# A change to a kernel

A Trainium2 kernel in raw Bass. Each change is traced through the code before it is run; then its result is given, and at the end why.

## The inputs

From the reference program:

~~~python
kernel_name = 'mk_decoder_postln_d1_seqx_r4_a7d312'
~~~

The reference program's inputs, by name, type and shape:

~~~text
x: float32 [16, 128, 256]
ctx_1024: float32 [16, 128, 256]
L0_attn_A: float32 [64, 64]
L0_attn_Bw: float32 [64, 256]
L0_attn_Bb: float32 [64]
L0_attn_Cw: float32 [256, 64]
L0_attn_Cb: float32 [256]
L0_attn_Dw: float32 [256, 256]
L0_attn_Db: float32 [256]
L0_attn_W_ih: float32 [384, 256]
L0_attn_b_ih: float32 [384]
L0_attn_W_hh: float32 [384, 128]
L0_attn_b_hh: float32 [384]
L0_attn_proj_w: float32 [256, 128]
L0_attn_proj_b: float32 [256]
L0_attn_gate_w: float32 [2, 256]
L0_attn_gate_b: float32 [2]
L0_xattn_Wq: float32 [256, 256]
L0_xattn_Wk: float32 [256, 256]
L0_xattn_Wv: float32 [256, 256]
L0_ffn_gate_w: float32 [256, 8]
L0_ffn_gate_b: float32 [8]
L0_ffn_w1: float32 [8, 256, 1024]
L0_ffn_b1: float32 [8, 1024]
L0_ffn_w2: float32 [8, 1024, 256]
L0_ffn_b2: float32 [8, 256]
~~~

## The kernel

This version passes the check below. Parts that the changes do not touch are left out, as marked.

~~~python
from contextlib import ExitStack
import concourse.bass as bass
from concourse import mybir
F32 = mybir.dt.float32
U32 = mybir.dt.uint32
F16 = mybir.dt.float16
BF16 = mybir.dt.bfloat16
ALU = mybir.AluOpType
ACT = mybir.ActivationFunctionType
AX = mybir.AxisListType
B, N, D = 16, 128, 256
SSM, RNN = 64, 128
FF, E = 1024, 8
S = B * N
CAP = int(1.25 * S / E)
CT = -(-CAP // 128)
P = 128
ST = P // B
TILES = S // P
CH = 2 * ST
CHUNKS = N // CH
HD = D // P
# ... lines 23 to 26 left out
W_TOP = 2.0 ** 7
TINY = 1e-24
PAIRS = ((0, 0), (1, 0), (0, 1))
V_FIRST = (1, 3, 9, 11)
V_EARLY = len(V_FIRST)
V_SLOTS = (2, 4, 6, 7, 9, 11)
PIECES = ("k0", "k1", "k2", "k3", "k4", "k5", "v0", "v1", "k6", "v2", "k7", "v3", "v4", "v5", "v6", "v7")
HI_STEP = (1, 1, 2, 2, 3, 3, 4, 5, 5, 6, 8, 8, 9, 10, 12, 13)
LO_STEP = (2, 3, 4, 5, 6, 6, 7, 7, 8, 8, 9, 9, 10, 13, 13, 14)
RET_DOWN = 2.0 ** -8
PE_WARM = 6
CC = {}
_at = 0
for _name, _w in (("ident", P), ("cosq", N), ("sinq", N), ("cosk", N), ("sink", N), ("mask", N),
# ... lines 41 to 45 left out
def mk_decoder_kernel(nc, xtok, xT, ctxT, consts, AbE, BwT, CwE, DwT, W_ihT, b_rows, bsel, iota, W_hhT, projT,
                      gateT, gate_b, WqT, WkT, WvT, rgwT, rgb, w1, b1, w2, b2, out):
    x2_d = nc.dram_tensor("x2_d", (S, D), F32, kind="Internal").ap()
    ybuf = nc.dram_tensor("ybuf", (2 * S, D), F32, kind="Internal").ap()
    with ExitStack() as ctx:
        def sb(name, shape, dt=F32):
            return ctx.enter_context(nc.sbuf_tensor(name, shape, dt))
# ... lines 53 to 69 left out
        pw = sb("pw", [RNN, D])
        bz = sb("bz", [3 * 32, RNN + D])
        bzp = sb("bzp", [3 * 32, RNN + D], BF16)
        bzq = sb("bzq", [3 * 32, RNN + D], BF16)
        bst = sb("bst", [3 * 32, 512], F16)
        iota16 = sb("iota16", [P, P + E * CT], F16)
        ones16 = sb("ones16", [3 * 32, P], F16)
        gw = sb("gw", [P, HD, 2])
        gb = sb("gb", [P, 2])
        wq = sb("wq", [P, HD, D])
# ... lines 80 to 90 left out
        xfin_t = [sb(f"xfin_t{j}", [P, HD, P]) for j in range(2)]
        xres = [sb(f"xres{j}", [P, D]) for j in range(2)]
        hist = [sb(f"hist{j}", [RNN, ST * 2 * B]) for j in range(2)]
# ... lines 94 to 121 left out
        cq = sb("cq", [P, 2 * N])
        gxs = sb("gxs", [P, 2])
        s1a = sb("s1a", [P, D])
        s1b = sb("s1b", [P, D])
        st1 = sb("st1", [P, 6])
# ... lines 127 to 132 stand in the diff
        tm = sb("tm", [P, 4, 2 * P])
        wsq = tm[:, 0:HD, :]
        qr = sb("qr", [P, HD, 2 * P])
        qp = [sb(f"qp{i}", [P, HD, 2 * P], F16) for i in range(2)]
        ret = sb("ret", [P, B, CH])
        rp = [sb(f"rp{i}", [P, B, CH], F16) for i in range(2)]
# ... lines 139 to 141 left out
        mv2 = sb("mv2", [P, 2, 2])
        ve2 = sb("ve2", [P, 2])
        rs2 = sb("rs2", [P, 2])
        x2 = sb("x2", [P, TILES, D])
# ... lines 146 to 200 left out
        zero = sb("zero", [P, D])
# ... lines 202 to 207 left out
        bank = [ctx.enter_context(nc.psum_tensor(f"bank{i}", [P, 512], F32)) for i in range(8)]
        RZ = bank[0:2]
        NS = bank[2:4]
        FB = bank[4]
        QB = bank[5]
        TB = bank[6]
        SC = bank[7]
        NW = 2 * ST * B
        names = ("w_hh w_k w_v w_rec w_fin w_att w_late w_in w_sel pz_ready c_load ctx_load0 ctx_load1 ctx_load2 ctx_load3 xin0 xin1 xfin0 xfin1 xres0 xres1 "
# ... lines 217 to 225 stand in the diff
        def ev(ap):
            return ap.rearrange("p (c two) -> p c two", two=2)[:, :, 0]
        def od(ap):
            return ap.rearrange("p (c two) -> p c two", two=2)[:, :, 1]
        def k_products(i):
            return ktm if i % 2 == 0 else x2[:].rearrange("p k d -> p (k d)")[:, 0:2048].rearrange("p (a b) -> p a b", a=4)
# ... lines 232 to 241 left out
        def halves(bk):
            return bk[:, 0:2 * (P + E)].rearrange("p (h c) -> p h c", h=2)[:, :, 0:P]
# ... lines 244 to 249 left out
        def _(sp):
# ... lines 251 to 318 left out
            for r in range(3):
                sp.wait_ge(q[f"ost{r}"], 16 * len(range(r, CHUNKS, 3)))
        @block.gpsimd
        def _(pool):
            def rot_k(i):
                pool.wait_ge(q["k_mul"], 4 * (i + 1))
                t = k_products(i)
                pool.tensor_tensor(kT[:, 0, bass.ts(i, 512)], t[:, 0, :], t[:, 1, :], ALU.subtract).then_inc(q["k_rot"], 1)
                pool.tensor_tensor(kT[:, 1, bass.ts(i, 512)], t[:, 2, :], t[:, 3, :], ALU.add).then_inc(q["k_rot"], 1)
            def rstd(var, eps, out_, ready, done, scratch, n):
                pool.wait_ge(var, n)
                pool.tensor_tensor(scratch[0], scratch[1], epst[:, 0:scratch[0].shape[-1]], ALU.add).then_inc(eps, 1)
                pool.wait_ge(eps, n)
# ... lines 332 to 368 stand in the diff
            pool.wait_ge(q["init_v"], INIT_V)
# ... lines 370 to 385 stand in the diff
                w = slice(j * TILES, (j + 1) * TILES)
                pool.wait_ge(q["hi1_ready"], j + 1)
                pool.tensor_tensor(hit[:, w, :], hi1[:, w, :], con("tok").unsqueeze(2).to_broadcast([P, TILES, E * CT]),
# ... lines 389 to 393 left out
            pool.wait_ge(q["x2_st"], 16 * CHUNKS)
# ... lines 395 to 443 left out
        def _(act):
            def rec(g, j, s):
                t = CH * g + ST * j + s
                act.wait_ge(q["rz_ready"], t + 1)
                nc.scalar.activation(od(rzb[:]), RZ[j][:, s * 2 * B:(s + 1) * 2 * B], ACT.Sigmoid).then_inc(q["r_ready"], 1)
# ... lines 449 to 471 stand in the diff
            def w_square(i):
                if i == 0:
# ... lines 474 to 479 left out
                nc.scalar.activation(wsq, (wq, wk, wv)[i][:], ACT.Square, accum_out=sq[:, i:i + 1]).then_inc(q["wsqs"], 1)
            def v_out(b):
                act.wait_ge(q["v_mm"], b + 1)
                nc.scalar.copy(vt[:, b, :], v_bank(b)[:, 0:D]).then_inc(q["v_copy"], 1)
# ... lines 484 to 490 left out
            def high(piece):
                i = int(piece[1:])
                if piece[0] == "k":
                    act.wait_ge(q["k_rot"], i + 1)
                    dst, src, k = kp[0][:, i % 2, bass.ts(i // 2, 512)], kT[:, i % 2, bass.ts(i // 2, 512)], 1
                else:
# ... lines 497 to 517 stand in the diff
                        if 2 <= s < 10:
                            c_square(2 * s - 4)
# ... lines 520 to 526 stand in the diff
                        if s == 1:
                            act.wait_ge(q["scl_done"], 1)
                        for n, piece in enumerate(PIECES):
                            if HI_STEP[n] == s:
                                high(piece)
            act.dma_start(wih[:], W_ihT.rearrange("(h p) r -> p h r", p=P)).then_inc(q["w_in"], 16)
            act.dma_start(whh[:], W_hhT).then_inc(q["w_hh"], 16)
            act.dma_start(bst[:], bsel).then_inc(q["w_sel"], 16)
# ... lines 535 to 547 stand in the diff
                        act.wait_ge(q[f"w{p // 2 + 1}l{j}"], 16 * i + 16)
                    src = quarter(w1t[j], w2t[j], p)
                    if p > 1 or not (isinstance(e, int) and e == 0):
# ... lines 551 to 556 left out
            def w_high(e, j, p):
                if p == 0:
                    act.wait_ge(q["wscl_ready"], 4 * e + 1)
                nc.scalar.activation(quarter(w1p[j][0], w2p[j][0], p), quarter(w1t[j], w2t[j], p), ACT.Copy,
                                     scale=wscl[j][:, p // 2:p // 2 + 1]).then_inc(q["w_hi"], 1)
            def exponentials(part, a, b):
# ... lines 563 to 569 stand in the diff
            squares(0, 0, 0)
            exponentials(1, TILES - 4, TILES)
            squares(1, 1, 0)
            def rows_high(e, j):
                act.wait_ge(q["xtr_ready"], e + 1)
                for h in range(HD):
                    nc.scalar.copy(xp[j][0][:, h, :], bank[h][:, 0:CAP]).then_inc(q["xhi_ready"], 1)
            def hidden(e, j, f):
# ... lines 578 to 582 left out
                nc.scalar.activation(h32[:, f % 4, :], bank[2 + f % 4][:, 0:CAP], ACT.Relu,
                                     bias=b1s[j][:, f:f + 1]).then_inc(q["h32_ready"], 1)
            def expert(i, j):
# ... lines 586 to 599 left out
                for h in range(HD):
                    nc.scalar.activation(yT[:, h, :], bank[6 + h][:, 0:CAP], ACT.Identity, scale=wund[j][:],
                                         bias=b2t[:, bass.ds(e * HD + h, 1)]).then_inc(q["yT_ready"], 1)
# ... lines 603 to 610 left out
            def weighted(c):
                act.wait_ge(q[f"yl{c}"], 32)
                nc.scalar.activation(yg[c][:, 0, :], yg[c][:, 0, :], ACT.Copy, scale=wt[:, 0, 2 * c:2 * c + 1]).then_inc(q["c_w"], 1)
            weighted(0)
            weighted(1)
            for c in range(CHUNKS):
# ... lines 617 to 621 left out
                for i in range(2):
                    last = nc.scalar.activation(ot[c % 3][:, i, :], cb[(2 * c + i) % 4], ACT.Identity,
                                                bias=nm3[:, c, i:i + 1], scale=rs3[:, c, i:i + 1])
                last.then_inc(q["o_ready"], 1)
        @block.tensor
        def _(pe):
            def mm(out_, lhsT, rhs, start=True, stop=True):
# ... lines 629 to 634 stand in the diff
                mm(RZ[j][:, 0:NW], bzq[:, 0:RNN], bst[:, 0:NW], start, False)
                return mm(NS[j][:, 0:NW], bzq[:, 0:RNN], bst[:, NW:2 * NW], start, False)
            def in_half(j, h):
                for i in range(3):
                    if i < 2:
                        o = RZ[j][:, 0:NW].rearrange("p (s i b) -> p i s b", i=2, b=B)[:, i]
# ... lines 641 to 644 left out
            def in_b(j):
                in_half(j, 1).then_inc(q["in_done"], 1)
            def rec(g, j, s, first=False):
# ... lines 648 to 656 left out
                if first:
# ... lines 658 to 660 left out
                    mm(RZ[j][:, 3 * P:3 * P + 16], ones16[:], no[:, 0:16], False, False).then_inc(q["rz_ready"], 1)
                    mm(NS[j][:, NW:NW + 16], ones16[:], no[:, 0:16], False, False).then_inc(q["ns_ready"], 1)
# ... lines 663 to 669 left out
                pe.wait_ge(q["h2_done"], t + 1)
# ... lines 671 to 673 left out
            def fin_a(n, j):
                pe.wait_ge(q[f"xfin{j}"], 16 * ((n - j) // 2 + 1) if isinstance(n, int) else 8 * n + (16 - 8 * j))
                if not isinstance(n, int) or n >= 1:
# ... lines 677 to 689 stand in the diff
                    for h in range(HD):
                        last = mm(TB[:, h * 256 + j * P:h * 256 + (j + 1) * P], x1[j][:, h * P:(h + 1) * P], con("perm"))
                last.then_inc(q["x1tr_ready"], 1)
            def q_proj(c, o):
                if o == 0:
# ... lines 695 to 702 stand in the diff
                    pe.wait_ge(q["x2_ready"], 2 * c + 1)
                if part == 0:
                    pe.wait_ge(q["ql_ready"], 2 * c + 2)
                for b in range(part * B // 2, (part + 1) * B // 2):
                    for i, (x, y, h) in enumerate((x, y, h) for x, y in PAIRS for h in range(HD)):
                        last = mm(bk[:].rearrange("p (c x) -> p c x", c=2)[:, :, b * CH:(b + 1) * CH], kp[x][:, h, b * N:(b + 1) * N],
                                  twice(of_batch(qp[y][:, h, :], b)), i == 0, i == 5)
                if part == 1:
                    last.then_inc(q["sc_ready"], 1)
            def mix(c, part, drain=False):
                bk = (NS[1], RZ[1]) if drain else (QB, SC)
                if part == 0:
                    pe.wait_ge(q["rl_ready"], c + 1)
                for b in range(part * B // 2, (part + 1) * B // 2):
                    for h in range(HD):
                        for i, (x, y) in enumerate(PAIRS):
                            last = mm(bk[h][:].rearrange("p (c j b t) -> p c j b t", c=2, j=2, b=B)[:, :, :, b, :],
                                      vp[x][:, b, h * P:(h + 1) * P], twice(rp[y][:, b, :]), i == 0, i == 2)
                if part == 1:
                    last.then_inc(q["pv_ready"], 1)
            def back(c):
                pe.wait_ge(q["res_ready"], 2 * c + 2)
                for j, bk in enumerate((QB, SC)):
                    for h in range(HD):
                        last = mm(bk[:, h * P:h * P + P + E], sT[:, h, j * P:(j + 1) * P], rgi[:, h, :], h == 0, h == 1)
                last.then_inc(q["back_ready"], 1)
# ... lines 729 to 736 left out
            def v_mm(b):
# ... lines 738 to 741 left out
                elif b > 0:
                    pe.wait_ge(q["v_copy"], b if b < V_EARLY else b - 1)
                for h in range(HD):
                    last = mm(v_bank(b)[:, 0:D], ctxb[:, h, b * N:(b + 1) * N], wv[:, h, :], h == 0, h == 1)
                last.then_inc(q["v_mm"], 1)
            def sums():
# ... lines 748 to 761 stand in the diff
                        pe.wait_ge(q["wsplit"], 2)
# ... lines 763 to 802 stand in the diff
                            pe.wait_ge(q["w_k"], 16)
                        if s == 1:
# ... lines 805 to 807 left out
                        if s in V_FIRST:
# ... lines 809 to 815 stand in the diff
                        if s == 15:
                            pe.wait_ge(q["kv_lo"], 16)
            no = zero[:].bitcast(F16)[0:3 * 32, :]
# ... lines 819 to 826 left out
            in_b(0)
            pe.wait_ge(q["bsplit"], 4)
            pe.wait_ge(q["w_sel"], 32)
# ... lines 830 to 849 stand in the diff
            q_proj(c, 1)
            mix(c - 1, 1)
            scores(c, 0, True)
            scores(c, 1, True)
            back(c - 1)
            mix(c, 0, True)
            mix(c, 1, True)
            pe.wait_ge(q["x2_ready"], 2 * c + 1)
            back(c)
            pe.wait_ge(q["rt"], RT_CUM)
# ... lines 860 to 862 left out
            last.then_inc(q["rmm"], 1)
# ... lines 864 to 946 left out
        def _(dve):
            def rec(g, j, s):
# ... lines 949 to 952 left out
                nc.vector.tensor_tensor_scan(ub[:], rzb[:, 0:2 * B], NS[j][:, s * 32:s * 32 + 32], 0.0,
                                             ALU.mult, ALU.add).then_inc(q["npre_ready"], 1)
                nc.vector.tensor_scalar(ev(mb[:]), od(rzb[:, 2 * B:4 * B]), hneg[:, 0:1], hup[:, 0:1], ALU.mult, ALU.add)
                nc.vector.tensor_tensor(od(mb[:]), od(rzb[:, 2 * B:4 * B]), h_of(pj, ps), ALU.mult).then_inc(q["zh_ready"], 1)
# ... lines 957 to 961 left out
                nc.vector.tensor_tensor_scan(h1[:], nb[:], mb[:], 0.0, ALU.mult, ALU.add).then_inc(q["h1_done"], 1)
                nc.vector.tensor_tensor_scan(hist[j][:, s * 32:(s + 1) * 32], nb[:], mb[:], 0.0, ALU.mult, ALU.add).then_inc(q["hist_done"], 1)
                dve.wait_ge(q["hist_done"], t + 1)
                nc.vector.tensor_tensor(h2[:], h_of(j, s), od(h1[:]), ALU.subtract).then_inc(q["h2_done"], 1)
# ... lines 966 to 975 stand in the diff
                nc.vector.bn_stats(st1[:], s1b[:]).then_inc(q["stat1"], 1)
                dve.wait_ge(q["init_v"], INIT_V)
                dve.wait_ge(q["stat1"], n + 1)
                nc.vector.bn_aggr(mv1[:], st1[:]).then_inc(q["var1"], 1)
# ... lines 980 to 992 stand in the diff
                    nc.vector.tensor_tensor(qp[1][:, h, :], qr[:, h, :], qp[0][:, h, :], ALU.subtract).then_inc(q["ql_ready"], 1)
            def ret_low(c):
                dve.wait_ge(q["rh_ready"], c + 1)
                nc.vector.tensor_tensor(rp[1][:], ret[:], rp[0][:], ALU.subtract).then_inc(q["rl_ready"], 1)
            def decay(c, bk=SC):
                dve.wait_ge(q["sc_ready"], c + 1)
                m = con("mask")[:, bass.ts(c, CH)].unsqueeze(1).to_broadcast([P, B, CH])
                nc.vector.tensor_tensor(ret[:], bk[:, 0:B * CH].rearrange("p (b t) -> p b t", t=CH), m,
                                        ALU.mult).then_inc(q["ret_ready"], 1)
            def residual(c, h, bk=(QB, SC)):
                if h == 0:
                    dve.wait_ge(q["x1R_ready"], c + 1)
                    dve.wait_ge(q["pv_ready"], c + 1)
                nc.vector.scalar_tensor_tensor(sT[:, h, :], bk[h][:, 0:256], und[:, 2:3], x1R[:, h, :],
                                               ALU.mult, ALU.add).then_inc(q["res_ready"], 1)
            def stats_2(c):
                dve.wait_ge(q["back_ready"], c + 1)
                for i, bk in enumerate((QB, SC)):
                    for h in range(HD):
                        last = nc.vector.bn_stats(st2[:, i, h, :], halves(bk)[:, h, :])
                last.then_inc(q["stat2"], 1)
            def var_2(c):
                dve.wait_ge(q["init_v"], INIT_V)
                dve.wait_ge(q["stat2"], c + 1)
                for i in range(2):
                    last = nc.vector.bn_aggr(mv2[:, i, :], st2[:, i, :, :])
                last.then_inc(q["var2"], 1)
            def logits(c, j):
                if j == 0:
                    dve.wait_ge(q["rstd2"], c + 1)
                bk = (QB, SC)[j]
                nc.vector.scalar_tensor_tensor(lg[:, bass.ds(2 * c + j, 1), :].rearrange("p o e -> p (o e)"), bk[:, P:P + E], rs2[:, j:j + 1],
                                               rgbt[:], ALU.mult, ALU.add).then_inc(q["lg_ready"], 1)
            def norm_2(c, j):
                bk = (QB, SC)[j]
                nc.vector.tensor_scalar(x2[:, bass.ds(2 * c + j, 1), :].rearrange("p o (h d) -> p (o h) d", h=HD), halves(bk), mv2[:, j, 0:1],
                                        rs2[:, j:j + 1], ALU.subtract, ALU.mult).then_inc(q["x2_ready"], 1)
# ... lines 1030 to 1050 left out
                nc.vector.tensor_scalar(nrm[:], nrm[:], TINY, None, ALU.max).then_inc(q["nrm_done"], 1)
# ... lines 1052 to 1055 left out
            def tables():
                dve.wait_ge(q["scl_done"], 1)
                nc.vector.tensor_scalar(cq[:], cst[:, CC["cosq"][0]:CC["sinq"][1]], scl[:, 0:1], None, ALU.mult).then_inc(q["scl_done"], 1)
# ... lines 1059 to 1063 left out
            def low(n):
                i = int(PIECES[n][1:])
                dve.wait_ge(q["kv_hi"], n + 1)
                if PIECES[n][0] == "k":
                    w = bass.ts(i // 2, 512)
                    dst, src, first, k = kp[1][:, i % 2, w], kT[:, i % 2, w], kp[0][:, i % 2, w], 1
                else:
# ... lines 1071 to 1077 stand in the diff
                        if s == 0:
# ... lines 1079 to 1110 stand in the diff
                        if s == 10:
                            dve.wait_ge(q["w_fin"], 16 * 5)
# ... lines 1113 to 1119 stand in the diff
                            scales()
                        if s == 10:
                            tables()
                        for n in range(len(PIECES)):
                            if LO_STEP[n] == s:
                                low(n)
            nc.vector.memset(ones16[:], 1.0).then_inc(q["pz_ready"], 1)
            nc.vector.memset(zero[:], 0.0).then_inc(q["pz_ready"], 1)
            nc.vector.memset(rzb[:], 0.0).then_inc(q["init_v"], 1)
            nc.vector.memset(nb[:], 0.0).then_inc(q["init_v"], 1)
            nc.vector.memset(hist[1][:], 0.0).then_inc(q["init_v"], 1)
# ... lines 1131 to 1138 left out
            nc.vector.tensor_tensor(bzr, bz[:], bzp[:], ALU.subtract).then_inc(q["bsplit"], 1)
# ... lines 1140 to 1144 left out
            nc.vector.tensor_tensor(bzq[64:96, :], bzr[64:96, :], bzq[64:96, :], ALU.subtract).then_inc(q["bsplit"], 1)
# ... lines 1146 to 1155 left out
            nc.vector.scalar_tensor_tensor(whp[1][:], whh[:], hdown[:, 0:1], whp[0][:], ALU.mult, ALU.subtract).then_inc(q["wsplit"], 1)
            dve.wait_ge(q["init_p"], INIT_P)
            nc.vector.memset(h1[:], 0.0).then_inc(q["h1_done"], 1)
# ... lines 1159 to 1168 stand in the diff
            fuse(n, 1, 0)
            fuse(n, 1, 1)
            decay(c - 1)
            stats_1(n)
            norm_1(n, 1)
            step = [0]
            def then(ins):
                step[0] += 1
                ins.then_inc(q["rt"], 1)
                dve.wait_ge(q["rt"], step[0])
            def soften(a, b, part):
                def bk(ap):
                    return ap.unsqueeze(2).to_broadcast([P, b - a, E])
                t = slice(a, b)
                dve.wait_ge(q["lg_ready"], b)
# ... lines 1184 to 1186 left out
                dve.wait_ge(q["ract"], part + 1)
# ... lines 1188 to 1360 left out
def _constants():
# ... lines 1362 to 1372 left out
    scale = base[None, :].astype(np.float64) ** (pos[:, None] / 512.0)
# ... lines 1374 to 1446 left out
~~~

## The check

Each version is built for the chip and then run in the instruction-level simulator with its race detector on. The run must end, and the outputs must be finite and agree with the reference within bounds. A version can fail by a data race, a semaphore race, a deadlock, NaN or inf, wrong values, a read of memory that it has not written, or a refusal by the build. The simulator fills memory that was never written with NaN and refuses most reads of bytes that still belong to an earlier tile. The race detector takes semaphore waits and drains, with what follows from them, as order. Queue order serves between TensorE's matmuls and transposes, except in the row-tile case below; on another engine it does not order a compute instruction's write after an earlier compute instruction's read, whatever the distance. It also counts as data races, when nothing orders them, two engines on one PSUM bank and 32-partition quadrant, reads included; two matmuls from different row tiles of one tiling mode into one bank and quadrant; and two Pool instructions in which different Q7 cores both read or both write the same 16 partitions, the cores being counted from each operand's start partition. A wait on an engine's compute instruction covers its earlier compute instructions. Most reads of SBUF or PSUM bytes last written under another tensor's name are refused, padding included.

## Change 1, to the kernel above

~~~diff
--- before.py
+++ after.py
@@ -127,6 +127,10 @@
         mv1 = sb("mv1", [P, 2])
         ve1 = sb("ve1", [P, 1])
         rs1 = sb("rs1", [P, 1])
+        ng1 = sb("ng1", [P, 1])
+        nm1 = sb("nm1", [P, 1])
+        ng2 = sb("ng2", [P, 2])
+        nm2 = sb("nm2", [P, 2])
         x1 = [sb(f"x1_{j}", [P, D]) for j in range(2)]
         x1T = sb("x1T", [P, HD, 2 * P])
         x1R = sb("x1R", [P, HD, 2 * P])
@@ -217,9 +221,9 @@
                  "init_v init_p hscale wsplit pw_ready bsplit k_mm k_mul k_rot v_mm v_copy wsqs csqs nsum cguard nrm_done inv_done scl_done gcent "
                  "kv_hi kv_lo "
                  "in_done rz_ready ns_ready r_ready sg_ready npre_ready n_ready zh_ready h1_done hist_done h2_done hs_done "
-                 "fin_ready gx_ready fuse_a fuse_b stat1 var1 eps1 rstd1 x1_ready x1tr_ready x1T_ready x1R_ready "
+                 "gate_ready fin_ready gx_ready fuse_a fuse_b stat1 var1 eps1 neg1 pow1 rstd1 shift1 x1_ready x1tr_ready x1T_ready x1R_ready "
                  "q_ready qmul_ready qr_ready qh_ready ql_ready sc_ready ret_ready rh_ready rl_ready pv_ready res_ready back_ready "
-                 "stat2 var2 eps2 rstd2 lg_ready x2_ready rt ract rmm "
+                 "stat2 var2 eps2 neg2 rstd2 shift2 lg_ready x2_ready rt ract rmm "
                  "zrow x2_st hi_ready hi1_ready hit_ready ws_ready ix_ready imm imm_read gix_ready xe0 xe1 w1l0 w1l1 w2l0 w2l1 xtr_ready xhi_ready xlo_ready h_mm h32_ready h_hi h_lo y_mm wsq_ready wnsum wnrm_ready winv_ready wscl_ready w_hi w_lo yT_ready ytr_ready yt_ready yst0 yst1 "
                  "yl0 yl1 yl2 yl3 yl4 yl5 yl6 yl7 c_w c_even c_odd c_b stat3 var3 eps3 neg3 pow3 rstd3 o_ready ost0 ost1 ost2")
         q = {n: sem(n) for n in names.split()}
@@ -332,37 +336,52 @@
                 pool.tensor_tensor(out_, scratch[0], mhalf[:, 0:scratch[0].shape[-1]], ALU.pow).then_inc(done, 1)
             def rstd_1(n):
                 rstd(q["var1"], q["eps1"], rs1[:], None, q["rstd1"], (ve1[:], mv1[:, 1:2]), n + 1)
-            def rot_q(c):
-                for h, op in enumerate((ALU.subtract, ALU.add)):
-                    pool.wait_ge(q["qmul_ready"], 2 * c + h + 1)
-                    pool.tensor_tensor(qr[:, h, :], tm[:, 2 * h, :], tm[:, 2 * h + 1, :], op).then_inc(q["qr_ready"], 1)
-            def q_low(c):
-                for h in range(HD):
-                    pool.wait_ge(q["qh_ready"], 2 * c + h + 1)
-                    pool.tensor_tensor(qp[1][:, h, :], qr[:, h, :], qp[0][:, h, :], ALU.subtract).then_inc(q["ql_ready"], 1)
-            def ret_low(c):
-                pool.wait_ge(q["rh_ready"], c + 1)
-                pool.tensor_tensor(rp[1][:], ret[:], rp[0][:], ALU.subtract).then_inc(q["rl_ready"], 1)
+            def rot_q(c, h):
+                pool.wait_ge(q["qmul_ready"], 2 * c + 2)
+                op = (ALU.subtract, ALU.add)[h]
+                pool.tensor_tensor(qr[:, h, :], tm[:, 2 * h, :], tm[:, 2 * h + 1, :], op).then_inc(q["qr_ready"], 1)
+            def q_low(c, h):
+                pool.wait_ge(q["qh_ready"], 2 * c + h + 1)
+                pool.tensor_tensor(qp[1][:, h, :], qr[:, h, :], qp[0][:, h, :], ALU.subtract).then_inc(q["ql_ready"], 1)
             def rstd_2(c):
                 rstd(q["var2"], q["eps2"], rs2[:], None, q["rstd2"], (ve2[:], mv2[:, :, 1]), c + 1)
-            def iteration(g, A, M):
-                if A:
-                    rstd_1(2 * g - 2)
-                    if not M:
-                        rot_k(3)
-                    rstd_1(2 * g - 1)
-                if A and not M:
-                    for i in range(8):
-                        pool.dma_start(ybuf[i * 4 * P:(i + 1) * 4 * P, :].rearrange("(k p) d -> p k d", p=P),
-                                       zero[:].unsqueeze(1).to_broadcast([P, 4, D])).then_inc(q["zrow"], 16)
-                if M:
-                    ret_low(g - 2)
-                if A:
-                    rot_q(g - 1)
-                if M:
-                    rstd_2(g - 2)
-                if A:
-                    q_low(g - 1)
+            def shift_1(g):
+                pool.tensor_tensor(ng1[:], zero[:, 0:1], mv1[:, 0:1], ALU.subtract).then_inc(q["neg1"], 1)
+                pool.wait_ge(q["neg1"], g - 1)
+                pool.wait_ge(q["rstd1"], 2 * g - 1)
+                pool.tensor_tensor(nm1[:], ng1[:], rs1[:], ALU.mult).then_inc(q["shift1"], 1)
+            def shift_2(c):
+                pool.tensor_tensor(ng2[:], zero[:, 0:2], mv2[:, :, 0], ALU.subtract).then_inc(q["neg2"], 1)
+                pool.wait_ge(q["neg2"], c + 1)
+                pool.wait_ge(q["rstd2"], c + 1)
+                pool.tensor_tensor(nm2[:], ng2[:], rs2[:], ALU.mult).then_inc(q["shift2"], 1)
+            def behind(g, s):
+                pool.wait_ge(q["h2_done"], CH * g + s + 2)
+            def iteration(g):
+                rstd_1(2 * g - 2)
+                shift_1(g)
+                rstd_1(2 * g - 1)
+                behind(g, 11)
+                rot_q(g - 1, 0)
+                behind(g, 12)
+                rot_q(g - 1, 1)
+                behind(g, 13)
+                q_low(g - 1, 0)
+                rstd_2(g - 2)
+                shift_2(g - 2)
+                behind(g, 14)
+                q_low(g - 1, 1)
+            def second():
+                rstd_1(0)
+                rot_k(3)
+                rstd_1(1)
+                for i in range(8):
+                    pool.dma_start(ybuf[i * 4 * P:(i + 1) * 4 * P, :].rearrange("(k p) d -> p k d", p=P),
+                                   zero[:].unsqueeze(1).to_broadcast([P, 4, D])).then_inc(q["zrow"], 16)
+                for h in range(HD):
+                    rot_q(0, h)
+                for h in range(HD):
+                    q_low(0, h)
             pool.memset(ones[:], 1.0).then_inc(q["init_p"], 1)
             pool.memset(mhalf[:], -0.5).then_inc(q["init_p"], 1)
             pool.memset(epst[:], EPS).then_inc(q["init_p"], 1)
@@ -370,16 +389,15 @@
             pool.wait_ge(q["init_p"], INIT_P)
             for i in range(3):
                 rot_k(i)
-            iteration(0, False, False)
             pool.wait_ge(q["nrm_done"], 1)
             pool.tensor_tensor(inv[:], nrm[:], mhalf[:], ALU.pow).then_inc(q["inv_done"], 1)
-            iteration(1, True, False)
+            second()
             with pool.Fori(2, CHUNKS) as g:
-                iteration(g, True, True)
+                iteration(g)
             rstd_1(TILES - 2)
             rstd_1(TILES - 1)
-            ret_low(CHUNKS - 2)
-            rot_q(CHUNKS - 1)
+            for h in range(HD):
+                rot_q(CHUNKS - 1, h)
             rstd_2(CHUNKS - 2)
             rstd_2(CHUNKS - 1)
             for j in range(2):
@@ -449,23 +467,30 @@
                 nc.scalar.activation(sgb[:], RZ[j][0:SSM, NW + s * B:NW + (s + 1) * B], ACT.Sigmoid).then_inc(q["sg_ready"], 1)
                 act.wait_ge(q["npre_ready"], t + 1)
                 nc.scalar.activation(od(nb[:]), od(ub[:]), ACT.Tanh).then_inc(q["n_ready"], 1)
-            def gates(n):
-                act.wait_ge(q["fin_ready"], n + 1)
+            def gates(n, j):
+                act.wait_ge(q["gate_ready"], n + 1)
                 for i in range(2):
-                    nc.scalar.activation(gxs[:, i:i + 1], TB[:, i:i + 1], ACT.Sigmoid, bias=gb[:, i:i + 1]).then_inc(q["gx_ready"], 1)
-            def x1T_copy(c):
+                    nc.scalar.activation(gxs[:, i:i + 1], RZ[j][:, 3 * P + i:3 * P + i + 1], ACT.Sigmoid, bias=gb[:, i:i + 1]).then_inc(q["gx_ready"], 1)
+            def x1T_copy(c, h):
                 act.wait_ge(q["x1tr_ready"], c + 1)
-                for h in range(HD):
-                    nc.scalar.copy(x1T[:, h, :], TB[:, h * 256:(h + 1) * 256]).then_inc(q["x1T_ready"], 1)
+                nc.scalar.copy(x1T[:, h, :], TB[:, h * 256:(h + 1) * 256]).then_inc(q["x1T_ready"], 1)
             def x1R_copy(c, first=False):
                 act.wait_ge(q["x1T_ready"], 2 * c + 2)
                 if not first:
                     act.wait_ge(q["res_ready"], 2 * c)
                 nc.scalar.copy(x1R[:], x1T[:]).then_inc(q["x1R_ready"], 1)
-            def q_high(c):
-                for h in range(HD):
-                    act.wait_ge(q["qr_ready"], 2 * c + h + 1)
-                    nc.scalar.copy(qp[0][:, h, :], qr[:, h, :]).then_inc(q["qh_ready"], 1)
+            def q_high(c, h):
+                act.wait_ge(q["qr_ready"], 2 * c + h + 1)
+                nc.scalar.copy(qp[0][:, h, :], qr[:, h, :]).then_inc(q["qh_ready"], 1)
+            def norm_1(g):
+                act.wait_ge(q["shift1"], g - 1)
+                nc.scalar.activation(x1[0][:], s1b[:], ACT.Identity, bias=nm1[:], scale=rs1[:]).then_inc(q["x1_ready"], 1)
+            def norm_2(c, j):
+                if j == 0:
+                    act.wait_ge(q["shift2"], c + 1)
+                    act.wait_ge(q["lg_ready"], 2 * c + 2)
+                nc.scalar.activation(x2[:, bass.ds(2 * c + j, 1), :].rearrange("p o (h d) -> p (o h) d", h=HD), halves((QB, SC)[j]), ACT.Identity,
+                                     bias=nm2[:, j:j + 1], scale=rs2[:, j:j + 1]).then_inc(q["x2_ready"], 1)
             def ret_high(c):
                 act.wait_ge(q["ret_ready"], c + 1)
                 nc.scalar.copy(rp[0][:], ret[:]).then_inc(q["rh_ready"], 1)
@@ -497,21 +522,43 @@
                     act.wait_ge(q["v_copy"], 2 * i + 2)
                     dst, src, k = vp[0][:, 2 * i:2 * i + 2, :], vt[:, 2 * i:2 * i + 2, :], 2
                 nc.scalar.activation(dst, src, ACT.Copy, scale=scl[:, k:k + 1]).then_inc(q["kv_hi"], 1)
-            def iteration(g, A, M):
+            def iteration(g):
+                for s in range(CH):
+                    rec(g, s // ST, s % ST)
+                    if s == 1:
+                        gates(2 * g - 1, 1)
+                    if s == 2:
+                        norm_1(g)
+                    if s == 6:
+                        ret_high(g - 2)
+                        x1T_copy(g - 1, 0)
+                    if s == 7:
+                        x1T_copy(g - 1, 1)
+                    if s == 12:
+                        x1R_copy(g - 1)
+                    if s == 13:
+                        q_high(g - 1, 0)
+                        gates(2 * g, 0)
+                    if s == 14:
+                        q_high(g - 1, 1)
+                    if s == 15:
+                        norm_2(g - 2, 0)
+                        norm_2(g - 2, 1)
+            def early(g, A):
                 for s in range(CH):
                     rec(g, s // ST, s % ST)
                     if A and s == 1:
-                        gates(2 * g - 1)
-                    if M and s == 6:
-                        ret_high(g - 2)
+                        gates(2 * g - 1, 1)
                     if A and s == 7:
-                        x1T_copy(g - 1)
+                        x1T_copy(g - 1, 0)
+                        x1T_copy(g - 1, 1)
                     if A and s == 11:
-                        x1R_copy(g - 1, not M)
+                        x1R_copy(g - 1, True)
                     if s == 13:
-                        gates(2 * g)
+                        gates(2 * g, 0)
                     if A and s == 14:
-                        q_high(g - 1)
+                        q_high(g - 1, 0)
+                        q_high(g - 1, 1)
                     if not A:
                         if s in V_FIRST:
                             v_out(V_FIRST.index(s))
@@ -520,7 +567,7 @@
                             c_square(2 * s - 3)
                         if 10 <= s < 13:
                             w_square(s - 10)
-                    elif not M:
+                    else:
                         if s in V_SLOTS:
                             for b in range(2):
                                 v_out(V_EARLY + 2 * V_SLOTS.index(s) + b)
@@ -535,13 +582,14 @@
             act.wait_ge(q["init_v"], INIT_V)
             act.wait_ge(q["init_p"], INIT_P)
             nc.scalar.activation(warm[:], epst[:, 0:1], ACT.Sigmoid)
-            iteration(0, False, False)
-            iteration(1, True, False)
+            early(0, False)
+            early(1, True)
             with act.Fori(2, CHUNKS) as g:
-                iteration(g, True, True)
-            gates(TILES - 1)
+                iteration(g)
+            gates(TILES - 1, 1)
             ret_high(CHUNKS - 2)
-            x1T_copy(CHUNKS - 1)
+            x1T_copy(CHUNKS - 1, 0)
+            x1T_copy(CHUNKS - 1, 1)
             def squares(e, j, i):
                 for p in range(4):
                     if p % 2 == 0:
@@ -563,7 +611,8 @@
                 act.wait_ge(q["rt"], RT_EXP[part])
                 nc.scalar.activation(pe_[:, a:b, :], pe_[:, a:b, :], ACT.Exp).then_inc(q["ract"], 1)
             exponentials(0, 0, TILES - 4)
-            q_high(CHUNKS - 1)
+            q_high(CHUNKS - 1, 0)
+            q_high(CHUNKS - 1, 1)
             x1R_copy(CHUNKS - 1)
             ret_high(CHUNKS - 1)
             act.wait_ge(q["w_late"], 80)
@@ -629,6 +678,8 @@
                 return nc.tensor.matmul(out_, lhsT, rhs, start=start, stop=stop, skip_group_check=True)
             def in_a(n, j):
                 pe.wait_ge(q[f"xin{j}"], 16 * ((n - j) // 2 + 1) if isinstance(n, int) else 8 * n + (16 - 8 * j))
+                if not isinstance(n, int) or n >= 2:
+                    pe.wait_ge(q["gx_ready"], 2 * n - 2)
                 in_bias(j)
                 in_half(j, 0)
             def in_bias(j, start=True):
@@ -677,13 +728,13 @@
                     pe.wait_ge(q["fuse_b"], n)
                 mm(FB[:, 0:D], hsb[j][:], cwe[:], True, False)
                 mm(FB[:, 0:D], xfin_t[j][:, 0, :], dw[:, 0, :], False, False)
-                mm(FB[:, D:2 * D], ones16[:], bzq[:, RNN:RNN + D], False, False)
+                for h in range(HD):
+                    last = mm(RZ[j][:, 3 * P:3 * P + 2], xfin_t[j][:, h, :], gw[:, h, :], h == 0, h == 1)
+                last.then_inc(q["gate_ready"], 1)
             def fin_b(n, j):
                 mm(FB[:, 0:D], xfin_t[j][:, 1, :], dw[:, 1, :], False, True)
-                mm(FB[:, D:2 * D], od(hist[j][:]), pw[:], False, True)
-                for h in range(HD):
-                    last = mm(TB[:, 0:2], xfin_t[j][:, h, :], gw[:, h, :], h == 0, h == 1)
-                last.then_inc(q["fin_ready"], 1)
+                mm(FB[:, D:2 * D], ones16[:], bzq[:, RNN:RNN + D], False, False)
+                mm(FB[:, D:2 * D], od(hist[j][:]), pw[:], False, True).then_inc(q["fin_ready"], 1)
             def x1_tr(c):
                 pe.wait_ge(q["x1_ready"], 2 * c + 2)
                 for j in range(2):
@@ -695,8 +746,7 @@
                     pe.wait_ge(q["x1T_ready"], 2 * c + 2)
                 for h in range(HD):
                     last = mm(TB[:, o * 256:(o + 1) * 256], wq[:, h, o * P:(o + 1) * P], x1T[:, h, :], h == 0, h == 1)
-                if o == 1:
-                    last.then_inc(q["q_ready"], 1)
+                last.then_inc(q["q_ready"], 1)
             def scores(c, part, drain=False):
                 bk = NS[0] if drain else SC
                 if part == 0 and not drain:
@@ -748,14 +798,43 @@
                 pe.wait_ge(q["wsqs"], 3)
                 pe.wait_ge(q["csqs"], HD * B)
                 pe.wait_ge(q["w_late"], 80)
-                pe.wait_ge(q["gx_ready"], 2)
+                pe.wait_ge(q["v_copy"], V_EARLY)
                 mm(TB[:, 64:67], ones[:], sq[:, 0:3])
                 for h in range(HD):
                     mm(TB[:, 96:96 + B], ones[:], sq[:, 3 + h * B:3 + (h + 1) * B], h == 0, h == 1)
                 for h in range(HD):
                     last = mm(TB[:, 72:72 + E], ones[:], rgw[:, h, :], h == 0, h == 1)
                 last.then_inc(q["nsum"], 1)
-            def iteration(g, A, M, has_next):
+            def iteration(g, has_next):
+                for s in range(CH):
+                    rec(g, s // ST, s % ST)
+                    if s == 0:
+                        fin_a(2 * g - 1, 1)
+                    if s == 1:
+                        fin_b(2 * g - 1, 1)
+                    if s in (2, 3):
+                        scores(g - 2, s - 2)
+                    if s == 4:
+                        in_a(2 * g + 1, 1)
+                    if s == 5:
+                        x1_tr(g - 1)
+                    if s == 6:
+                        in_b(1)
+                    if s in (7, 10):
+                        mix(g - 2, (s - 7) // 3)
+                    if s in (8, 9):
+                        q_proj(g - 1, s - 8)
+                    if s == 11:
+                        fin_a(2 * g, 0)
+                    if s == 12:
+                        back(g - 2)
+                    if s == 13:
+                        fin_b(2 * g, 0)
+                    if has_next and s == 14:
+                        in_a(2 * g + 2, 0)
+                    if has_next and s == 15:
+                        in_b(0)
+            def early(g, A):
                 for s in range(CH):
                     rec(g, s // ST, s % ST, not A and s == 0)
                     if not A and s == 0:
@@ -763,40 +842,27 @@
                     if A and s == 0:
                         fin_a(2 * g - 1, 1)
                     if A and s == 1:
-                        pe.wait_ge(q["gx_ready"], 4 * g - 2)
-                        if not M:
-                            pe.wait_ge(q["gcent"], 1)
-                            pe.wait_ge(q["nrm_done"], 1)
+                        pe.wait_ge(q["gcent"], 1)
+                        pe.wait_ge(q["nrm_done"], 1)
                         fin_b(2 * g - 1, 1)
-                    if M and s in (2, 4):
-                        scores(g - 2, (s - 2) // 2)
                     if s == 3:
                         in_a(2 * g + 1, 1)
                     if s == 5:
                         in_b(1)
                     if A and s == 6:
-                        pe.wait_ge(q["gx_ready"], 4 * g)
                         x1_tr(g - 1)
-                    if M and s in (7, 9):
-                        mix(g - 2, (s - 7) // 2)
                     if A and s in (8, 10):
                         q_proj(g - 1, (s - 8) // 2)
-                    if M and s == 11:
-                        back(g - 2)
                     if s == 12:
                         if not A:
                             pe.wait_ge(q["w_fin"], 16 * 5)
                             pe.wait_ge(q["pw_ready"], 1)
                         fin_a(2 * g, 0)
                     if s == 13:
-                        if A:
-                            pe.wait_ge(q["qmul_ready"], 2 * g)
-                        else:
-                            pe.wait_ge(q["v_copy"], V_EARLY)
                         fin_b(2 * g, 0)
-                    if has_next and s == 14:
+                    if s == 14:
                         in_a(2 * g + 2, 0)
-                    if has_next and s == 15:
+                    if s == 15:
                         in_b(0)
                     if not A:
                         if s == 0:
@@ -809,7 +875,7 @@
                             v_mm(V_FIRST.index(s))
                         if s == 15:
                             sums()
-                    elif not M:
+                    else:
                         if s in V_SLOTS:
                             for b in range(2):
                                 v_mm(V_EARLY + 2 * V_SLOTS.index(s) + b)
@@ -830,20 +896,19 @@
             pe.wait_ge(q["init_v"], INIT_V)
             pe.wait_ge(q["init_p"], INIT_P)
             in_bias(0, False)
-            iteration(0, False, False, True)
-            iteration(1, True, False, True)
+            early(0, False)
+            early(1, True)
             with pe.Fori(2, CHUNKS - 1) as g:
-                iteration(g, True, True, True)
-            iteration(CHUNKS - 1, True, True, False)
+                iteration(g, True)
+            iteration(CHUNKS - 1, False)
             c = CHUNKS - 1
             pe.wait_ge(q["hs_done"], N + 1)
             pe.wait_ge(q["h2_done"], N + 1)
             fin_a(TILES - 1, 1)
-            pe.wait_ge(q["gx_ready"], 2 * TILES - 2)
             fin_b(TILES - 1, 1)
             scores(c - 1, 0)
             scores(c - 1, 1)
-            pe.wait_ge(q["gx_ready"], 2 * TILES)
+            pe.wait_ge(q["qmul_ready"], 2 * c)
             x1_tr(c)
             mix(c - 1, 0)
             q_proj(c, 0)
@@ -966,10 +1031,13 @@
             def fuse(n, j, part):
                 if part == 0:
                     dve.wait_ge(q["gx_ready"], 2 * n + 2)
+                    dve.wait_ge(q["fin_ready"], n + 1)
                     dve.wait_ge(q[f"xres{j}"], 16 * ((n - j) // 2 + 1) if isinstance(n, int) else 8 * n + (16 - 8 * j))
                     nc.vector.scalar_tensor_tensor(s1a[:], FB[:, 0:D], gxs[:, 0:1], xres[j][:], ALU.mult, ALU.add).then_inc(q["fuse_a"], 1)
                 else:
                     dve.wait_ge(q["fuse_a"], n + 1)
+                    if not isinstance(n, int):
+                        dve.wait_ge(q["x1_ready"], n)
                     nc.vector.scalar_tensor_tensor(s1b[:], FB[:, D:2 * D], gxs[:, 1:2], s1a[:], ALU.mult, ALU.add).then_inc(q["fuse_b"], 1)
             def stats_1(n):
                 dve.wait_ge(q["fuse_b"], n + 1)
@@ -980,13 +1048,17 @@
             def norm_1(n, j):
                 dve.wait_ge(q["rstd1"], n + 1)
                 nc.vector.tensor_scalar(x1[j][:], s1b[:], mv1[:, 0:1], rs1[:], ALU.subtract, ALU.mult).then_inc(q["x1_ready"], 1)
-            def rotate(c, h):
-                dve.wait_ge(q["q_ready"], c + 1)
-                for i, (half, w) in enumerate(((0, 0), (1, 1)) if h == 0 else ((1, 0), (0, 1))):
-                    tab = cq[:, bass.ds(c * CH + w * N, CH)].rearrange("p (j t) -> p j t", j=2).unsqueeze(2).to_broadcast([P, 2, B, ST])
-                    last = nc.vector.tensor_tensor(tm[:, 2 * h + i, :].rearrange("p (j b t) -> p j b t", j=2, b=B),
-                                                   TB[:, half * 256:(half + 1) * 256].rearrange("p (j b t) -> p j b t", j=2, b=B), tab, ALU.mult)
-                last.then_inc(q["qmul_ready"], 1)
+            def turn(c, o, i):
+                dve.wait_ge(q["q_ready"], 2 * c + o + 1)
+                n, w = ((0, 0), (2, 1), (3, 0), (1, 1))[2 * o + i]
+                tab = cq[:, bass.ds(c * CH + w * N, CH)].rearrange("p (j t) -> p j t", j=2).unsqueeze(2).to_broadcast([P, 2, B, ST])
+                last = nc.vector.tensor_tensor(tm[:, n, :].rearrange("p (j b t) -> p j b t", j=2, b=B),
+                                               TB[:, o * 256:(o + 1) * 256].rearrange("p (j b t) -> p j b t", j=2, b=B), tab, ALU.mult)
+                if i == 1:
+                    last.then_inc(q["qmul_ready"], 1)
+            def rotate(c, o):
+                for i in range(2):
+                    turn(c, o, i)
             def q_low(c):
                 for h in range(HD):
                     dve.wait_ge(q["qh_ready"], 2 * c + h + 1)
@@ -1071,7 +1143,41 @@
                     w = slice(2 * i, 2 * i + 2)
                     dst, src, first, k = vp[1][:, w, :], vt[:, w, :], vp[0][:, w, :], 2
                 nc.vector.scalar_tensor_tensor(dst, src, scl[:, k:k + 1], first, ALU.mult, ALU.subtract).then_inc(q["kv_lo"], 1)
-            def iteration(g, A, M):
+            def iteration(g):
+                for s in range(CH):
+                    rec(g, s // ST, s % ST)
+                    if s == 0:
+                        stats_1(2 * g - 2)
+                    if s in (1, 2):
+                        fuse(2 * g - 1, 1, s - 1)
+                    if s == 3:
+                        stats_1(2 * g - 1)
+                    if s == 4:
+                        norm_1(2 * g - 1, 1)
+                    if s == 5:
+                        decay(g - 2)
+                    if s == 6:
+                        ret_low(g - 2)
+                    if s == 8:
+                        turn(g - 1, 0, 0)
+                    if s == 9:
+                        turn(g - 1, 0, 1)
+                        turn(g - 1, 1, 0)
+                    if s == 10:
+                        turn(g - 1, 1, 1)
+                        residual(g - 2, 0)
+                    if s == 11:
+                        residual(g - 2, 1)
+                    if s == 12:
+                        stats_2(g - 2)
+                    if s == 13:
+                        var_2(g - 2)
+                    if s in (13, 14):
+                        fuse(2 * g, 0, s - 13)
+                    if s == 15:
+                        logits(g - 2, 0)
+                        logits(g - 2, 1)
+            def early(g, A):
                 for s in range(CH):
                     rec(g, s // ST, s % ST)
                     if A:
@@ -1079,32 +1185,16 @@
                             stats_1(2 * g - 2)
                         if s == 1:
                             norm_1(2 * g - 2, 0)
-                        if s == 2:
-                            fuse(2 * g - 1, 1, 0)
-                        if s == 3:
-                            fuse(2 * g - 1, 1, 1)
-                    if A:
+                        if s in (2, 3):
+                            fuse(2 * g - 1, 1, s - 2)
                         if s == 4:
                             stats_1(2 * g - 1)
                         if s == 5:
                             norm_1(2 * g - 1, 1)
-                    if M:
-                        if s == 5:
-                            decay(g - 2)
-                        if s == 10:
-                            residual(g - 2, 0)
-                            residual(g - 2, 1)
-                    if A and s in (11, 12):
-                        rotate(g - 1, s - 11)
-                    if M:
-                        if s == 13:
-                            stats_2(g - 2)
-                            var_2(g - 2)
+                        if s in (11, 12):
+                            rotate(g - 1, s - 11)
                     if s in (14, 15):
                         fuse(2 * g, 0, s - 14)
-                        if M:
-                            logits(g - 2, s - 14)
-                            norm_2(g - 2, s - 14)
                     if not A:
                         if s >= 1:
                             k_rotate(s - 1)
@@ -1113,7 +1203,7 @@
                             nc.vector.tensor_scalar(pw[:], pw[:], hdown[:, 0:1], None, ALU.mult).then_inc(q["pw_ready"], 1)
                         if s == 15:
                             norms()
-                    elif not M:
+                    else:
                         if s == 0:
                             k_rotate(15)
                         if s == 1:
@@ -1159,10 +1249,10 @@
             nc.vector.memset(h2[:], 0.0).then_inc(q["h2_done"], 1)
             nc.vector.memset(mb[:], 0.0).then_inc(q["hs_done"], 1)
             nc.vector.memset(st2[:], 0.0).then_inc(q["x2_ready"], 1)
-            iteration(0, False, False)
-            iteration(1, True, False)
+            early(0, False)
+            early(1, True)
             with dve.Fori(2, CHUNKS) as g:
-                iteration(g, True, True)
+                iteration(g)
             n, c = TILES - 1, CHUNKS - 1
             stats_1(n - 1)
             norm_1(n - 1, 0)
~~~

### Trace

1. Hunks in order.
- Tiles: adds ng1, nm1, ng2, nm2 (24 bytes per partition).
- Names: adds gate_ready, neg1, pow1, shift1, neg2, shift2.
- Pool: ret_low goes to DVE. rot_q and q_low are split by h. Adds shift_1, shift_2, behind, iteration(g) and second().
- ACT: gates reads RZ[j] columns 384:386 instead of TB. x1T_copy and q_high are split. Adds norm_1 (x1[0]) and norm_2 (x2, from QB and SC).
- PE: in_a waits gx_ready. The gate matmuls move from fin_b/TB to fin_a/RZ[j]. q_proj increments q_ready for both o. sums waits v_copy. Adds a new schedule; several gx_ready and qmul_ready waits go.
- DVE: fuse waits fin_ready and x1_ready. rotate becomes turn(c, o, i), waiting `q["q_ready"], 2 * c + o + 1`. Adds a new schedule.

2. Shift path at g=2. Pool rstd_1(2) waits var1>=3, then ng1 reads mv1[:,0:1], neg1>=1, rstd1>=3, and nm1 makes shift1=1. ACT norm_1(2) waits shift1>=1 and reads s1b, nm1 and rs1. Can DVE overwrite mv1 or s1b first? fuse(3,1,1) waits x1_ready>=3: DVE gave 2 in early(1), and ACT gives the third. stats_1(3) follows it, and Pool's rewrite of rs1 needs var1>=4. That `dve.wait_ge(q["x1_ready"], n)` protects s1b, mv1, rs1 and nm1. At g=15 the values are 29, 14 and 29, consistent.

3. x1_ready has two incrementing engines. ACT gives 2g-1, and DVE gives 2g only after waiting for 2g-1. ACT's next increment needs a later shift_1, which needs var1 from DVE after norm_1(2g-1). The increments are chained, so no semaphore race shows here.

4. The zero operand of shift_1 is written by a DVE memset ahead of the init_v increments, and Pool waits init_v. All Pool operands start at partition 0, so each core keeps to its own partitions. ACT's Identity with [P,1] scale and bias from SBUF is a legal form.

5. Gate matmuls in RZ[j]. Their h==0 has start=True, which by the Trainium skill's PSUM page clears the bits of the whole bank in the written quadrants. Does that break a live group? fin_a(2g-1,1) runs at s=0 while rec uses RZ[0], and RZ[1] is restarted by in_a(2g+1,1) at s=4. fin_a(2g,0) runs at s=11 while rec uses RZ[1], and in_a(2g+2,0) follows at s=14. Columns 384:386 lie beyond NW+128=384. The data left in the rest of the bank is already consumed, so no live sum is hit.

6. Is the gate result read before in_a overwrites it? For n=2g+2, in_a waits gx_ready>=4g+2, which gates(2g,0) delivers. For n=2g+1 it waits 4g, from gates(2g-1,1). In early, in_a(2) waits 2, in_a(3) waits 4 and in_a(4) waits 6, all supplied one step or more earlier. ACT's last rec reads of the bank come before gates on ACT, so the same gx_ready waits order in_a after them too.

7. norm_2 on ACT reads QB and SC. DVE logits read the same banks, and `act.wait_ge(q["lg_ready"], 2 * c + 2)` puts them first. PE's next scores waits x2_ready>=2c+1 for its own c. With one initial increment from the memset, that means both norm_2 calls of the chunk before. mv2 is next written at s=13 of the following iteration. Pool's shift_2 precedes q_low(.,1), whose ql_ready feeds scores, sc_ready and decay. Ordered.

8. TB between chunks. x1_tr(g-1) at s=5 waits x1_ready>=2g, whose last increment is DVE's norm_1(2g-1), later on DVE than turn(g-2,...). So the removed qmul_ready wait is replaced by that chain. In the drain, mix(c,...,True) writes RZ[1] after x1_tr(15), which needs x1_ready=32 and hence fuse(31) and gx_ready=64.

9. TB inside one chunk. Before, `if o == 1:` guarded the q_ready increment, so DVE read TB only once both halves were written. Now `last.then_inc(q["q_ready"], 1)` fires after o=0, and turn(c,0,0) waits only q_ready>=2c+1. TB is one PSUM bank: o=0 writes columns 0:256, and o=1 writes columns 256:512 of the same bank on all 128 partitions. Can DVE's read of the first half overlap PE's write of the second?

10. Run g=2, c=1.
- PE s=8: rec(t=40), q_proj(1,0), making q_ready=3 (early gave 2).
- PE s=9: rec(t=41), waiting `h2_done >= t + 1` = 42, then q_proj(1,1). Its only wait, x1T_ready, sits under `if o == 0:`, so the o=1 call has none.
- DVE s=8: rec(t=40), whose h2 raises h2_done to 42 (one initial increment plus t=0..40), then turn(1,0,0), reading TB[:,0:256] after q_ready>=3.
- DVE s=9: rec(t=41), turn(1,0,1), again reading TB[:,0:256].
turn(1,0,0) comes after the h2 that releases PE's rec(41). PE can therefore reach q_proj(1,1) without turn(1,0,0) having finished. In the other direction, turn waits for q_ready=3 and not 4. turn(1,0,1) waits through rec(41) only for PE work issued before q_proj(1,1).

11. Might an omitted wait in PE's rec(41) cover the turn? DVE issues the turn after all of rec(40) and before rec(41). A wait by rec(41) on a DVE recurrence result can be for rec(40) at the latest, since rec(41) on DVE itself needs PE's output. qmul_ready is raised only at i==1, after rec(41). No recurrence wait can cover turn(1,0,0).

12. Different columns do not help: the PSUM page counts collisions by bank and quadrant, and the check does likewise. Early is clean: q_proj runs at s=8 and 10, while rotate starts at s=11 behind rec(11), which on PE follows q_proj(0,1). In the drain, the PE lines shown have no wait on a turn of chunk c before q_proj(c,1), so the same exposure recurs.

13. Deadlock check on the new loop. behind(g,14) needs h2_done=16g+16, given by rec(14). Pool's q_low(.,0) needs q_high at ACT s=13, which needs rot_q at behind 11. rstd_2 needs var2 at DVE s=13. fuse(2g,0,0) needs fin_b at PE s=13 and gates at ACT s=13. ret_low at s=6 feeds mix at s=7. back at s=12 follows residual at s=11. No cycle appears.

14. Weighing: the normalization split, the gate move and the x2_ready handover hold on the printed lines. The fault is the early release of TB: in the first loop trip TensorE writes TB while VectorE reads the same bank, with no order either way. The forecast is a PSUM bank data race between q_proj(c,1) and turn(c,0,·).

Verdict before the run: it fails with a data race (chance of passing: 5 in 100).

### Result

The version failed with a data race.

~~~text
PsumBankConflict: PSUM bank conflict (core 0): PE WRITE(bank6) and the earlier DVE READ(bank6) both use PSUM bank 6, partitions 0-31, and nothing orders them: the earlier instruction is DVE instruction #385 and engine PE is only synchronized with DVE instructions through #384.
Prior Instruction I-5297 : DVE TensorTensor out=[dt.float32@tm_set:[[1024, 128], [1, 256]]] in=[dt.float32@bank6_set:[[512, 128], [1, 256]], dt.float32@cq_set:R[DVE_tmp_5302][[256, 128], [8, 2], [0, 16], [1, 8]]] op=AluOpType.mult 
Current Instruction I-2505 :  PE Matmult out=[dt.float32@bank6_set+256:[[512, 128], [1, 256]]] in=[dt.float32@x1T_set:[[512, 128], [1, 256]], dt.float32@wq_set+128:[[512, 128], [1, 128]]] start_tensor_calc=True stop_tensor_calc=False tile_size=(128, 128) tile_position=(0, 0) 
~~~

## Trying a fix

Steps 9 to 11 found it: bank6 is TB, the DVE read is `turn(c, 0, 0)`, and the PE write at +256 is `q_proj(c, 1)`. Both `turn` halves need the second count. Separately, the drain lost Pool's `ret_low(CHUNKS - 2)`; likely nothing supplies `rl_ready` 15, so DVE must.

~~~diff
--- before.py
+++ after.py
@@ -1050,5 +1050,5 @@
                 nc.vector.tensor_scalar(x1[j][:], s1b[:], mv1[:, 0:1], rs1[:], ALU.subtract, ALU.mult).then_inc(q["x1_ready"], 1)
             def turn(c, o, i):
-                dve.wait_ge(q["q_ready"], 2 * c + o + 1)
+                dve.wait_ge(q["q_ready"], 2 * c + 2)
                 n, w = ((0, 0), (2, 1), (3, 0), (1, 1))[2 * o + i]
                 tab = cq[:, bass.ds(c * CH + w * N, CH)].rearrange("p (j t) -> p j t", j=2).unsqueeze(2).to_broadcast([P, 2, B, ST])
@@ -1262,4 +1262,5 @@
             stats_1(n)
             norm_1(n, 1)
+            ret_low(c - 1)
             step = [0]
             def then(ins):
~~~

VectorE now reads TB only after both `q_proj` calls, in loop and drain. At s=8 DVE has finished the `h2` for which PE's next `rec` waits, so PE reaches `q_proj(c, 1)` without that turn: no cycle. The drain's `ret_low(14)` follows ACT's `ret_high` and brings `rl_ready` to 15. The risk is a left-out drain line that already calls it, or another unordered pair hidden behind the first failure. A pass is more likely than not. Chance of passing: 77 in 100.

The patched version passed the check.

The run confirms that the two edits together pass; neither was tested alone, and no chip ran the patched version. The race is cured by ordering: `turn(c, 0, 0)` no longer overlaps `q_proj(c, 1)`, so the early release by halves is given up. The same line covers the drain as far as its turns go through `turn`; their calls stand in left-out lines. "`rl_ready` 15" and "`ret_low(14)`" are wrong: CHUNKS is 8, giving 7 and `ret_low(6)`. The missing drain call was a guess at left-out lines.

## Why change 1 failed

The rule is the check's, and the Trainium skill's PSUM page agrees: two engines may not use one bank and quadrant together, even in disjoint columns. On a chip, overlapping accesses raise PSUM_COLLISION and mostly give wrong reads. Before the change, one increment after both halves protected these lines. The drain has a second, likely fault, under another rule: when a call is deleted on one engine, some instruction must still raise the count that is awaited.

The trace in hindsight. Steps 9 to 11 decided it. Step 11 rested partly on left-out `rec` lines; the message's "only synchronized with DVE instructions through #384" bears it out.

False: step 2's "At g=15 the values are 29, 14 and 29". CHUNKS is 128/16=8, so the last g is 7, giving 13, 6 and 13. Step 8's "x1_ready=32 and hence fuse(31) and gx_ready=64" should be 16, fuse(15) and 32, and its "x1_tr(15)" should be x1_tr(7).

Step 1's "ret_low goes to DVE" misses the drain: Pool's `ret_low(CHUNKS - 2)` is deleted with no printed replacement. The loop gives rl_ready=6, while `mix(c - 1, 0)` waits for 7, a likely deadlock that no run showed and that step 13 never reached. The patched version adds `ret_low(c - 1)`. Step 12's drain exposure was not run by itself.

To carry over. When a semaphore that covered both halves of a PSUM bank is split per half, check that any two engines' accesses to that bank in a shared 32-partition quadrant are still ordered, here the second half's TensorE write and the first half's VectorE read, because disjoint columns do not separate them. When a helper moves between engines, recount its drain calls too.
